# A change to a kernel

A Trainium2 kernel in raw Bass. Each change is traced through the code before it is run; then its result is given, and at the end why.

## The inputs

From the reference program:

~~~python
kernel_name = 'mk_gnn_resnorm_d4_gnn_r8_260f5a'
~~~

The reference program's inputs, by name, type and shape:

~~~text
x: float32 [1250, 512]
src: int32 [21250]
dst: int32 [21250]
edge_attr_4: float32 [21250, 4]
edge_attr_8: float32 [21250, 8]
L0_gnn_W_gat: float32 [512, 512]
L0_gnn_att_src: float32 [8, 64]
L0_gnn_att_dst: float32 [8, 64]
L0_gnn_gat_bias: float32 [512]
L0_gnn_bn_gamma: float32 [512]
L0_gnn_bn_beta: float32 [512]
L0_gnn_W_skip: float32 [512, 512]
L0_gnn_b_skip: float32 [512]
L1_gnn_W_up0: float32 [128, 128]
L1_gnn_W_up1: float32 [128, 128]
L1_gnn_W_mlp1: float32 [8, 64]
L1_gnn_W_mlp2: float32 [64, 64]
L1_gnn_W_mlp3: float32 [64, 64]
L1_gnn_W_mlp4: float32 [64, 512]
L1_gnn_W_out0: float32 [256, 128]
L1_gnn_W_out1: float32 [256, 128]
L2_gnn_W: float32 [512, 512]
L2_gnn_a: float32 [1024, 1]
L2_gnn_base_w: float32 [512, 512]
L2_gnn_spline_w: float32 [512, 512, 8]
L3_gnn_w: float32 [512, 1024]
~~~

## The kernel

This version passes the check below. Parts that the changes do not touch are left out, as marked.

~~~python
import numpy as np
import concourse.bass as bass
from concourse import mybir
from contextlib import ExitStack
N, D, E = 1250, 512, 21250
H, C = 8, 64
MUL, HID = 128, 64
NP, NB = 125, 10
KT = D // 128
EC = E // NP
GT = 4
GS = GT * 128
G = (E + NB * (GS - 1)) // GS
G += G % 2
RW = 16
R_DL, R_SRCF, R_SRCI, R_Y, R_F = 0, 1, 2, 4, 8
NEG = -1.0e30
SLOPE = 0.2
EPS = 1e-5
SB = 10
ROUNDS = EC // SB
NSPL = 8
STEP = 2.0 / 5
KAPPA = (1.0 / 6.0) ** (1.0 / 3.0)
SILU2 = 1.679177
WR = 5
LEAD = 2
POOL_P = (1, 4, 7)
assert NB % WR == 0 and G % 4 == 0
HB = NB // 2
assert NP * NB == N and NP * EC == E and ROUNDS * SB == EC and ROUNDS % 2 == 1
class Chain:
    def __init__(self, eng, sem):
        self.eng, self.sem, self.n, self.i, self.per, self.at = eng, sem, 0, None, 0, 0
    def link(self, ins):
        ins.then_inc(self.sem, 1)
        self.at += 1
        if self.i is None:
            self.n, self.at = self.n + self.at, 0
            self.eng.wait_ge(self.sem, self.n)
        else:
            self.eng.wait_ge(self.sem, self.i * self.per + (self.n + self.at))
    def trail(self, ins):
        ins.then_inc(self.sem, 1)
        self.at += 1
        self.eng.wait_ge(self.sem, (0 if self.i is None else self.i * self.per) + (self.n + self.at - 1))
    def enter(self, i, per):
        self.i, self.per, self.at = i, per, 0
    def leave(self, times):
        assert self.at == self.per, (self.at, self.per)
        self.n += times * self.per
        self.i, self.at = None, 0
def build(nc, a, out):
# ... lines 54 to 56 left out
    ALU = mybir.AluOpType
    ACT = mybir.ActivationFunctionType
    X = mybir.AxisListType.X
    ctx = ExitStack()
    with ctx:
        def sb(name, shape, dt=f32):
            return ctx.enter_context(nc.sbuf_tensor(name, shape, dt))
        def dram(name, shape, dt=f32):
            return nc.dram_tensor(name, shape, dt, kind="Internal").ap()
        def sem(name):
            return ctx.enter_context(nc.semaphore(name))
# ... lines 68 to 75 left out
        cnt_s = sb("cnt_s", [NP, NB, N], u16)
# ... lines 77 to 90 left out
        ARENA = 29550
        arena = sb("arena", [128, ARENA])
        def at(off, shape, dt=f32):
            size = int(np.prod(shape[1:]))
            words = size if dt in (f32, f32r, i32, u32) else (size + 1) // 2
            assert off + words <= ARENA
            v = arena[:shape[0], off:off + words]
            if dt != f32:
                v = v.bitcast(dt)
            if len(shape) == 3:
                v = v.rearrange("p (a b) -> p a b", a=shape[1])
            if len(shape) == 4:
                v = v.rearrange("p (a b c) -> p a b c", a=shape[1], b=shape[2])
            return v
        PS = ctx.enter_context(nc.psum_tensor("PS", [128, 8, 512], f32))
        o = [0]
        def nxt(shape, dt=f32):
            v = at(o[0], shape, dt)
            o[0] += int(np.prod(shape[1:]))
            return v
# ... lines 111 to 115 left out
        EMP = 54
# ... lines 117 to 127 left out
        h_sb = at(23120, [NP, NB, D])
# ... lines 129 to 144 left out
        nslot = sb("nslot", [128, 2])
        ohtmp = sb("ohtmp", [128, NP])
        cnt_ev = at(5600, [NP, 2, N], u16)
        nomask = at(13000, [NP, NB, N], bf16)
        as_b = at(2000, [NP, 2, N])
        junk = at(4600, [NP, 2, N], bf16)
        uvrow_sb = at(8000, [2 * H, N])
        UV = at(0, [NP, 2, 2, N])
        wt = at(5000, [NP, WR, N])
        cnt_pool = (at(11400, [NP, N]), at(18020, [NP, N]), at(28300, [NP, N]))
        OT = at(13000, [128, KT, N])
        hs = at(19300, [NP, NB, 3 * C])
        rrow = at(21400, [128, N])
        fT = at(5900, [2 * 8, 2, GS])
        hid = at(19300, [128, 2, 3, GS])
        w_m1, w_m2, w_m3 = sb("w_m1", [2 * 8, 128]), sb("w_m2", [128, 128]), sb("w_m3", [128, 128])
        fsl = sb("fsl", [128, 2, GT, 2 * 8])
        bnp = sb("bnp", [128, 3, KT])
        bst1 = sb("bst1", [128, KT, 5, 6])
# ... lines 164 to 234 left out
        s_e_ok = sem("s_e_ok")
# ... lines 236 to 247 left out
        s_h3_ok = sem("s_h3_ok")
        s_h3_out0 = sem("s_h3_out0")
        s_h3_out1 = sem("s_h3_out1")
        s_h3hi_ok = sem("s_h3hi_ok")
        s_h_cp = sem("s_h_cp")
        s_h_ps = sem("s_h_ps")
        s_head_free = sem("s_head_free")
        s_hid_ok = sem("s_hid_ok")
        s_hs_ok = sem("s_hs_ok")
        s_l2_agg = sem("s_l2_agg")
        s_l2_cp = sem("s_l2_cp")
        s_ln_sd = sem("s_ln_sd")
        s_ln_var = sem("s_ln_var")
        s_max_stage = sem("s_max_stage")
        s_min_ok = sem("s_min_ok")
        s_mlp_done = sem("s_mlp_done")
        s_mlp_ps = sem("s_mlp_ps")
        s_mt_cp = sem("s_mt_cp")
        s_mt_ps = sem("s_mt_ps")
        s_norm_ok = sem("s_norm_ok")
        s_nslot_ok = sem("s_nslot_ok")
        s_o_cp = sem("s_o_cp")
        s_o_ps = sem("s_o_ps")
        s_oh_ok = sem("s_oh_ok")
        s_oha_ok = sem("s_oha_ok")
        s_ohd_ok = sem("s_ohd_ok")
        s_out_done = sem("s_out_done")
        s_p2_ok = sem("s_p2_ok")
        s_p3_ok = sem("s_p3_ok")
        s_p_ok = sem("s_p_ok")
        s_pp_ok = sem("s_pp_ok")
        s_prefix_cp = sem("s_prefix_cp")
        s_prefix_ps = sem("s_prefix_ps")
        s_prod_ok = sem("s_prod_ok")
        s_pslot_ok = sem("s_pslot_ok")
        s_pv_done = sem("s_pv_done")
        s_q_ok = sem("s_q_ok")
        s_rec_in = sem("s_rec_in")
        s_rec_ok = sem("s_rec_ok")
        s_recs_clear = sem("s_recs_clear")
# ... lines 288 to 291 left out
        s_rows_ps = sem("s_rows_ps")
        s_rrow_ok = sem("s_rrow_ok")
        s_sa_ok = sem("s_sa_ok")
        s_scat_done = sem("s_scat_done")
# ... lines 296 to 357 left out
        def kview(w):
            return w.rearrange("(k p) n -> p k n", p=128)
        def bass_row(v, p):
            return v.rearrange("(a n) -> a n", a=1).to_broadcast([p, v.shape[0]])
        @block.sync
        def _(sp):
# ... lines 364 to 408 left out
            with sp.Fori(0, H // 2) as i:
                for par in range(2):
                    sp.wait_ge(s_uv_free, i * 2 + (par + 1))
                    for q in range(2):
                        sp.dma_start(UV[:, par, q, :], uv_rows[bass.ds(i * 2 + (par + q * H), 1), :].to_broadcast([NP, N]))\
                          .then_inc(s_uv_in0 if par == 0 else s_uv_in1, 16)
            sp.wait_ge(s_norm_ok, H // 2 + 1)
            sp.dma_start(w_up0, a["L1_gnn_W_up0"]).then_inc(s_w1_in, 16)
            sp.dma_start(w_up1, a["L1_gnn_W_up1"]).then_inc(s_w1_in, 16)
# ... lines 418 to 424 left out
            def load_h3(pair, par):
                for q in range(2):
                    sp.dma_start(h3[q * HID:(q + 1) * HID, par, :],
                                 h3_rows[bass.ds(pair, 1), par * HID:(par + 1) * HID, :].rearrange("q p n -> (q p) n"))\
                      .then_inc(s_h3_in0 if par == 0 else s_h3_in1, 16)
            def load_recs(pair, par):
                sp.dma_start(gld[:, par, :], recs.rearrange("(i g p t) k -> i g p (t k)", g=2, p=128, t=GT)
                             [bass.ds(pair, 1), par, :, :].rearrange("i p k -> (i p) k"))\
                  .then_inc(s_gld_in0 if par == 0 else s_gld_in1, 16)
# ... lines 434 to 467 left out
        def _(pool):
# ... lines 469 to 488 left out
            def scatter_round(j, sl, n_staged, n_out):
                sent = s_scattered0 if sl == 0 else s_scattered1
                if n_out is not None:
                    pool.wait_ge(sent, n_out)
                    pool.nop(nofuse=True)
                pool.tensor_copy(stage_pos[:, sl, :], pos[:, bass.ds(j * SB, SB)])
                pool.tensor_copy(stage_rec[:, sl, :, :], rec[:, bass.ds(j * SB, SB), :]).then_inc(s_staged, 1)
                pool.wait_ge(s_staged, n_staged)
                pool.nop(nofuse=True)
                for k in range(SB):
                    pool.indirect_dma_start(out=recs, out_offset=bass.IndirectOffsetOnAxis(stage_pos[:, sl, k:k + 1], 0),
                                            in_=stage_rec[:, sl, k, :], in_offset=None).then_inc(sent, 16)
# ... lines 501 to 507 left out
            with pool.Fori(0, G // 2) as i:
                for par in range(2):
                    pool.wait_ge(s_cnt_ps, i * 2 + (par + 1))
                    pool.tensor_copy(pslot[:, par, :], rec_sb[:, bass.ds(i * 2 + par, 1), :].rearrange("p a k -> p (a k)"))\
                        .then_inc(s_pslot_ok, 1)
                    pool.wait_ge(s_pslot_ok, i * 2 + (par + 1))
                    pool.nop(nofuse=True)
                    for k in range(GT - 1):
                        ins = pool.tensor_scalar(oh_dst[:, par * GT + k, 0:NP], iota_dst[:],
                                                 pslot[:, par, k * RW + R_DL:k * RW + R_DL + 1], None, ALU.is_equal)
                    ins.then_inc(s_ohd_ok, 1)
            with pool.Fori(0, G // 4) as i:
                for q in range(2):
                    pool.wait_ge(s_ft_ps, i * 2 + (q + 1))
                    for hf in range(2):
                        ins = pool.tensor_copy(fsl[:, q, :, hf * 8:hf * 8 + 8],
                                               rec_sb[:, bass.ds(i * 4 + (2 * q + hf), 1), :]
                                               .rearrange("p a (t k) -> p (a t) k", k=RW)[:, :, R_F:R_F + 8])
                    ins.then_inc(s_fs_ok, 1)
            pool.wait_ge(s_mlp_done, 1)
            pool.memset(hs[:, :, C:2 * C], 1.0)
            h5 = h_sb.rearrange("p b (h c) -> p b h c", h=H)
            for par in range(2):
                pool.tensor_copy(hs[:, :, par * 2 * C:par * 2 * C + C], h5[:, :, par, :]).then_inc(s_hs_ok, 1)
            def pool_head(h, par, fill, norm):
                for n, sblk in enumerate(POOL_P):
                    pool.wait_ge(s_e_ok, h * NB + (sblk + 1))
                    pool.nop(nofuse=True)
                    w = wt[:, sblk % WR, :]
                    pool.tensor_scalar(w, w, 1.0, None, ALU.min).then_inc(s_min_ok, 1)
                    pool.wait_ge(s_min_ok, h * len(POOL_P) + (n + 1))
                    pool.tensor_tensor(w, w, cnt_pool[n], ALU.mult).then_inc(s_pp_ok, 1)
                    if fill and n == 0:
                        pool.wait_ge(s_pv_done, h * NB + WR)
                        c0 = (1 - par) * 2 * C
                        pool.tensor_copy(hs[:, :, c0:c0 + C],
                                         h5[:, :, bass.ds(h + 1, 1), :].rearrange("p b h c -> p b (h c)")).then_inc(s_hs_ok, 1)
                if norm is not None:
                    normalise(norm)
            def normalise(i):
                pool.wait_ge(s_rrow_ok, i + 1)
                pool.nop(nofuse=True)
                o_i = OT[:, bass.ds(i, 1), :].rearrange("p a n -> p (a n)")
                nc.gpsimd.tensor_tensor(o_i, o_i, rrow, ALU.mult).then_inc(s_norm_ok, 1)
            pool_head(0, 0, False, None)
            with pool.Fori(0, H // 2 - 1) as i:
                pool_head(i * 2 + 1, 1, True, None)
                pool_head(i * 2 + 2, 0, True, i)
            pool_head(H - 1, 1, False, None)
            normalise(H // 2 - 1)
            for sl in range(2):
                pool.wait_ge(s_xup_out0 if sl == 0 else s_xup_out1, 16 * NB // 2)
            pool.wait_ge(s_acc_zero, 1)
            def gathers(par, n, n_in):
                pool.wait_ge(s_gld_in0 if par == 0 else s_gld_in1, n_in)
                pool.nop(nofuse=True)
                pool.tensor_copy(gidx[:, par, :], gld[:, par, :].bitcast(u32).rearrange("p (t k) -> p t k", k=RW)[:, :, R_SRCI])
                pool.tensor_copy(gslot[:, par, :], gld[:, par, :])\
                    .then_inc(s_gidx_ok, 1)
                pool.wait_ge(s_gidx_ok, n)
                pool.nop(nofuse=True)
                for k in range(GT):
                    pool.indirect_dma_start(out=ring[:, par * GT + k, :], out_offset=None, in_=xup,
                                            in_offset=bass.IndirectOffsetOnAxis(gidx[:, par, k:k + 1], 0))\
                        .then_inc(s_gath[par * GT + k], 16)
            def add_group(g, par):
                bv = pool.value_load(gblk[0:1, bass.ds(g, 1)], min_val=0, max_val=NB - 1)
                pool.wait_ge(s_gsum_ok, g + 3)
                pool.wait_ge(s_acc_free, g + 2)
                pool.nop(nofuse=True)
                d = acc[:, bass.ds(bv * 1024, 1024)]
                pool.tensor_tensor(d, gsum[:, par, :], d, ALU.add).then_inc(s_acc_free, 1)
# ... lines 580 to 593 left out
            for k in range(NB):
                pool.tensor_copy(cnt50[:, k, :], cnt_s[:, k, :]).then_inc(s_p3_ok, 1)
        @block.tensor
        def _(pe):
            t = nc.tensor
            def transposes(src, ready, done, copied, banks, copied0=0):
                for b in range(NB):
                    if ready is not None:
                        pe.wait_ge(*ready(b))
                    if b >= 2:
                        pe.wait_ge(copied, copied0 + b - 1)
                    for k in range(KT):
                        ins = t.transpose(PS[:, banks[b % 2], k * 128:k * 128 + NP], src(b, k), ident[:NP, :NP])
                    ins.then_inc(done, 1)
            def node_product(lhs, rhs, nk, done, copied, banks, cols=D):
                for b in range(NB):
                    if b >= 2:
                        pe.wait_ge(copied, b - 1)
                    for k in range(nk):
                        ins = t.matmul(PS[:NP, banks[b % 2], 0:cols], lhs(b, k), rhs(k), start=(k == 0), stop=(k == nk - 1))
                    ins.then_inc(done, 1)
            def blk_of(v):
                return lambda b, k: v[:, k, b * NP:(b + 1) * NP]
            def rows_product(w, nr, xt, done, b0):
                for q in range(3):
                    n0, n1 = q * 512, min(N, (q + 1) * 512)
                    for k in range(KT):
                        ins = t.matmul(PS[:nr, b0 + q, 0:n1 - n0], w[:, k, 0:nr], xt[:, k, n0:n1], start=(k == 0), stop=(k == KT - 1))
                    ins.then_inc(done, 1)
            def cols_product(w, nr, xt, done, bank):
                for b in range(NB):
                    for k in range(KT):
                        ins = t.matmul(PS[:NP, bank, b * nr:(b + 1) * nr], xt[:, k, b * NP:(b + 1) * NP], w[:, k, 0:nr],
                                       start=(k == 0), stop=(k == KT - 1))
                ins.then_inc(done, 1)
            def uv_transposes(src, nr, done, b0):
                for b in range(NB):
                    ins = t.transpose(PS[:nr, b0 + b // 4, (b % 4) * NP:(b % 4 + 1) * NP], src[:, b, 0:nr], ident[:NP, :NP])
                ins.then_inc(done, 1)
            pe.wait_ge(s_consts, 1)
            pe.wait_ge(s_tot_ok, 1)
            t.matmul(PS[:NP, 5, 0:NB], upper[:NP, :NP], tot, start=True, stop=True)
            t.matmul(PS[:, 5, 16:16 + NB], ones[:NP, 0:128], tot, start=True, stop=True).then_inc(s_prefix_ps, 1)
            pe.wait_ge(s_x_in, 16)
            transposes(lambda b, k: x_sb[:, b, k * 128:(k + 1) * 128], None, s_xt_ps, s_xt_cp, (6, 7))
# ... lines 639 to 673 left out
            def feat_transposes(n):
                for q in range(2):
                    pe.wait_ge(s_fs_ok, n + (q + 1))
                    for k in range(GT):
                        ins = t.transpose(PS[:16, 6 + q, k * 128:(k + 1) * 128], fsl[:, q, k, :], ident[:])
                    ins.then_inc(s_ft_ps, 1)
            def edge_layer(l, w, n, n3):
                for q in range(2):
                    if l == 0:
                        pe.wait_ge(s_ft_cp, n + (q + 1))
                    else:
                        pe.wait_ge(s_hid_ok, n3 + (2 * (l - 1) + q + 1))
                    t.matmul(PS[:, 4 + q, :], w[:], fT[:, q, :] if l == 0 else hid[:, q, l - 1, :], start=True, stop=True)\
                        .then_inc(s_mlp_ps, 1)
            def edge_layers(n, n3, ahead):
                edge_layer(0, w_m1, n, n3)
                edge_layer(1, w_m2, n, n3)
                if ahead:
                    feat_transposes(n + 2)
                edge_layer(2, w_m3, n, n3)
                for q in range(2):
                    pe.wait_ge(s_hid_ok, n3 + (4 + q + 1))
            feat_transposes(0)
            with pe.Fori(0, G // 4 - 1) as i:
                edge_layers(i * 2, i * 6, True)
            edge_layers(G // 2 - 2, (G // 2 - 2) * 3, False)
            pe.wait_ge(s_uv_ok, 1)
            uv_transposes(uv, 2 * H, s_uvt_ps, 0)
            pe.wait_ge(s_uvrow_ok, 1)
            with pe.Fori(0, H // 2) as i:
                for par in range(2):
                    pe.wait_ge(s_hs_ok, i * 2 + (par + 1))
                    pe.wait_ge(s_head_free, i * 2 + (par + 1))
                    for sblk in range(NB):
                        if sblk in POOL_P:
                            n_p = len(POOL_P)
                            pe.wait_ge(s_pp_ok, i * (2 * n_p) + (par * n_p + POOL_P.index(sblk) + 1))
                        else:
                            n_p = NB - len(POOL_P)
                            pe.wait_ge(s_p_ok, i * (2 * n_p) + (par * n_p + len([b for b in range(sblk) if b not in POOL_P]) + 1))
                        for q in range(3):
                            n0, n1 = q * 512, min(N, (q + 1) * 512)
                            ins = t.matmul(PS[:, 3 * par + q, 0:n1 - n0], hs[:, sblk, par * C:par * C + 2 * C],
                                           wt[:, sblk % WR, n0:n1], start=(sblk == 0), stop=(sblk == NB - 1))
                        ins.then_inc(s_pv_done, 1)
            def back(b):
                if b >= 2:
                    pe.wait_ge(s_o_cp, b - 1)
                for k in range(KT):
                    ins = t.transpose(PS[:NP, 6 + b % 2, k * 128:(k + 1) * 128], OT[:, k, b * NP:(b + 1) * NP], ident[:])
                ins.then_inc(s_o_ps, 1)
            def x1_transposes(b):
                pe.wait_ge(s_x_ok, b + 1)
                if b >= 2:
                    pe.wait_ge(s_xt1_cp, b - 1)
                for k in range(4):
                    src = x_sb[:, b, 0:MUL] if k == 0 else x_sb[:, b, MUL + k - 1:D:3]
                    ins = t.transpose(PS[:, 4 + b % 2, k * 128:k * 128 + NP], src, ident[:NP, :NP])
                ins.then_inc(s_xt1_ps, 1)
            def linear_up(b):
                pe.wait_ge(s_xt1_cp, b + 1)
                if b == 0:
                    pe.wait_ge(s_w1_in, 16 * 6)
                if b >= 2:
                    pe.wait_ge(s_xup_cp, b - 1)
                for k in range(4):
                    ins = t.matmul(PS[:NP, 2 + b % 2, k * MUL:(k + 1) * MUL], xT1[:, k, b * NP:(b + 1) * NP],
                                   w_up0 if k == 0 else w_up1, start=True, stop=True)
                ins.then_inc(s_xup_ps, 1)
# ... lines 743 to 752 left out
            def tpw(k, par):
                cols = slice(k * 128, (k + 1) * 128)
                t.matmul(PS[:, tpw_bank[k], :], h3r[:, par, cols], w4r[:, 0, :], start=True, stop=False)
                t.matmul(PS[:, tpw_bank[k], :], h3r[0:HID, par, cols], w4r[0:HID, 1, :], start=False, stop=True).then_inc(s_tpw_ps, 1)
            def scat(par, k):
                for q in range(2):
                    ins = t.matmul(PS[:NP, 2 + 2 * par + q, :], sel[:, par * GT + k, :], prod[:, k, q * 512:(q + 1) * 512],
                                   start=(k == 0), stop=(k == GT - 1))
                ins.then_inc(s_scat_done, 1)
# ... lines 762 to 775 left out
            def x2_transposes(b):
                pe.wait_ge(s_x_ok, NB + b + 1)
                if b >= 2:
                    pe.wait_ge(s_xt2_cp, b - 1)
                for k in range(KT):
                    ins = t.transpose(PS[:, 6 + b % 2, k * 128:k * 128 + NP], x_sb[:, b, k * 128:(k + 1) * 128], ident[:NP, :NP])
                ins.then_inc(s_xt2_ps, 1)
            def msg_transposes(b):
                if b >= 2:
                    pe.wait_ge(s_mt_cp, 2 * (b - 1))
                for c in range(8):
                    ins = t.transpose(PS[:, 2 * (b % 2) + c // 4, (c % 4) * 128:(c % 4) * 128 + NP],
                                      acc[:, b * 1024 + c * 128:b * 1024 + (c + 1) * 128], ident[:NP, :NP])
                    if c % 4 == 3:
                        ins.then_inc(s_mt_ps, 1)
# ... lines 791 to 816 left out
            def agg_part(w, b0, k):
                for q in range(3):
                    n0, n1 = q * 512, min(N, (q + 1) * 512)
                    ins = t.matmul(PS[:, b0 + q, 0:n1 - n0], w, P50[:, k, n0:n1], start=(k == 0), stop=(k == NB - 1))
                return ins
            def x_feat(k, f):
                return x_sb[:, k, f * 128:(f + 1) * 128]
# ... lines 824 to 834 left out
            def spline_step(slot, first, last):
                for b in range(HB):
                    for k in range(KT):
                        ins = t.matmul(PS[:NP, b, :], basis[:, slot, (k * HB + b) * NP:(k * HB + b + 1) * NP],
                                       w_sp[:, slot, k * D:(k + 1) * D], start=(first and k == 0), stop=(last and k == KT - 1),
                                       skip_group_check=True)
                ins.then_inc(s_sp_free, 1)
# ... lines 842 to 888 left out
        def _(act):
            A = nc.scalar.activation
            def ln_sqrt(layer, b):
                act.wait_ge(s_ln_var, (layer - 1) * NB + b + 1)
                A(rstd[:, b:b + 1], mv[:, b, 1:2], ACT.Sqrt, bias=epsc[:NP, :]).then_inc(s_ln_sd, 1)
            def evac_T(dst, done, copied, banks, layer=0, then=None):
                if layer:
                    ln_sqrt(layer, 0)
                for b in range(NB):
# ... lines 898 to 900 left out
                    A(dst[:, :, b * NP:(b + 1) * NP],
                      PS[:, banks[b % 2], :].rearrange("p (k n) -> p k n", k=KT)[:, :, 0:NP], ACT.Copy).then_inc(copied, 1)
                    if then and b >= 1:
                        then(b - 1)
                if then:
                    then(NB - 1)
            def evac_rows(dst, nr, done, copied, b0):
                for q in range(3):
                    n0, n1 = q * 512, min(N, (q + 1) * 512)
                    act.wait_ge(done, q + 1)
                    A(dst[:, n0:n1], PS[:nr, b0 + q, 0:n1 - n0], ACT.Copy).then_inc(copied, 1)
            def evac_uv(dst, nr, b0, ok, done):
                act.wait_ge(done, 1)
                for q in range(3):
                    n0, n1 = q * 4 * NP, min(N, (q + 1) * 4 * NP)
                    ins = A(dst[:, n0:n1], PS[:nr, b0 + q, 0:n1 - n0], ACT.Copy)
                ins.then_inc(ok, 1)
            evac_T(xT, s_xt_ps, s_xt_cp, (6, 7))
            for b in range(NB):
                act.wait_ge(s_h_ps, b + 1)
                A(h_sb[:, b, :], PS[:NP, 6 + b % 2, :], ACT.Copy).then_inc(s_h_cp, 1)
            evac_rows(rows16, 2 * H, s_rows_ps, s_rows_cp, 0)
            act.wait_ge(s_cols_ps, 1)
            A(sc[:].rearrange("p b n -> p (b n)"), PS[:NP, 3, 0:NB * 2 * H], ACT.Copy).then_inc(s_cols_cp, 1)
            def last_onehot(par, n, n3):
                act.wait_ge(s_pslot_ok, n)
                A(nslot[:, par:par + 1], pslot[:, par, 3 * RW + R_DL:3 * RW + R_DL + 1], ACT.Copy, scale=-1.0).then_inc(s_nslot_ok, 1)
                act.wait_ge(s_nslot_ok, n3 + 1)
                A(ohtmp[:], iota_dst[:], ACT.Abs, bias=nslot[:, par:par + 1]).then_inc(s_nslot_ok, 1)
                act.wait_ge(s_nslot_ok, n3 + 2)
                A(oh_dst[:, par * GT + GT - 1, 0:NP], ohtmp[:], ACT.Relu, scale=-1.0, bias=1.0).then_inc(s_oha_ok, 1)
                act.wait_ge(s_oha_ok, n)
            def counts_out(par, n):
                act.wait_ge(s_cnt_ps, n + 2)
                act.wait_ge(s_cnt_flushed, n)
                psv = PS[:NP, 3 * par:3 * par + 3, :].rearrange("p a n -> p (a n)")[:, 0:N]
                A(cnt_ev[:, par, :], psv, ACT.Copy).then_inc(s_cnt_left, 1)
            last_onehot(0, 1, 0)
            last_onehot(1, 2, 2)
# ... lines 940 to 955 left out
            def feat_in(n):
                for q in range(2):
                    act.wait_ge(s_ft_ps, n + (q + 3))
                    A(fT[:, q, :], PS[:16, 6 + q, :], ACT.Copy).then_inc(s_ft_cp, 1)
            def edge_silu(n, n3, n8, ahead):
                for l in range(3):
# ... lines 962 to 968 left out
                for q in range(2):
                    act.wait_ge(s_hid_ok, n3 + (4 + q + 1))
                    act.dma_start(h3_rows[bass.ds(n + q, 1), :, :].rearrange("q p n -> (q p) n"), hid[:, q, 2, :])\
                       .then_inc(s_h3_out0 if q == 0 else s_h3_out1, 16)
            feat_in(0)
            with act.Fori(0, G // 4 - 1) as i:
                edge_silu(i * 2, i * 6, i * 16, True)
            edge_silu(G // 2 - 2, (G // 2 - 2) * 3, 16 * (G // 4 - 1), False)
            act.wait_ge(s_h3_out0, 16 * (G // 4 + 1))
            act.wait_ge(s_h3_out1, 16 * (G // 4 + 1))
            act.sem_inc(s_mlp_done, 2)
            evac_uv(uvrow_sb, 2 * H, 0, s_uvrow_ok, s_uvt_ps)
            def evac_head(h, i, par):
                act.wait_ge(s_pv_done, h * NB + (NB + WR))
                num, den = par * C, C - par * C
                pv = PS[:, 3 * par:3 * par + 3, :].rearrange("p a n -> p (a n)")[:, 0:N]
                if par == 0:
                    act.wait_ge(s_norm_ok, i + 1)
                A(rrow[num:num + C, :], pv[den:den + C, :], ACT.Copy)
                A(OT[num:num + C, bass.ds(i, 1), :].rearrange("p a n -> p (a n)"), pv[num:num + C, :], ACT.Copy)\
                    .then_inc(s_head_free, 1)
            def act_head(h, par, before):
                for sblk in range(NB):
                    act.wait_ge(s_t_ok, h * NB + (sblk + 1))
                    A(wt[:, sblk % WR, :], wt[:, sblk % WR, :], ACT.Exp, bias=c2[:, par, sblk:sblk + 1]).then_inc(s_e_ok, 1)
                    if sblk == 2 and before is not None:
                        evac_head(*before)
            act_head(0, 0, None)
            with act.Fori(0, H // 2 - 1) as i:
                act_head(i * 2 + 1, 1, (i * 2, i, 0))
                act_head(i * 2 + 2, 0, (i * 2 + 1, i, 1))
            act_head(H - 1, 1, (H - 2, H // 2 - 1, 0))
            evac_head(H - 1, H // 2 - 1, 1)
            act.wait_ge(s_var_ok, 1)
            A(scl1[:], mv1[:, :, 1], ACT.Sqrt, bias=epsc[:, :]).then_inc(s_bnsd_ok, 1)
            act.wait_ge(s_bn_ok, 1)
            for k in range(KT):
                ins = A(OT[:, k, :], OT[:, k, :], ACT.Gelu, scale=scl1[:, k:k + 1], bias=shf1[:, k:k + 1])
            ins.then_inc(s_gelu_ok, 1)
            def xup_out(b):
                act.wait_ge(s_xup_ps, b + 1)
                if b >= 2:
                    act.wait_ge(s_xup_out0 if b % 2 == 0 else s_xup_out1, 16 * (b // 2))
                A(xup_st[:, b % 2, :], PS[:NP, 2 + b % 2, :], ACT.Copy, scale=float(MUL) ** -0.5).then_inc(s_xup_cp, 1)
            evac_T(xT1, s_xt1_ps, s_xt1_cp, (4, 5), 1, xup_out)
            def round_hidden(par, n):
                act.wait_ge(s_h3_in0 if par == 0 else s_h3_in1, n)
                A(h3r[:, par, :], h3[:, par, :], ACT.Copy).then_inc(s_h3hi_ok, 1)
            def scale_weights(i, par):
                act.wait_ge(s_gidx_ok, i * 2 + (par + 1))
# ... lines 1019 to 1030 left out
            def sums_out(g, par):
                act.wait_ge(s_scat_done, g * GT + 2 * GT)
                act.wait_ge(s_acc_free, g + 1)
                A(gsum[:, par, :], PS[:NP, 2 + 2 * par:4 + 2 * par, :].rearrange("p a n -> p (a n)"), ACT.Copy)\
                    .then_inc(s_gsum_ok, 1)
# ... lines 1036 to 1048 left out
            def x2_in(b):
                act.wait_ge(s_xt2_ps, b + 1)
                A(xT2[:, :, b * NP:(b + 1) * NP],
                  PS[:, 6 + b % 2, :].rearrange("p (k n) -> p k n", k=KT)[:, :, 0:NP], ACT.Copy).then_inc(s_xt2_cp, 1)
            for b in range(NB):
                for q in range(2):
# ... lines 1055 to 1073 left out
            act.wait_ge(s_cols2_ps, 1)
            A(sc[:, :, 0:2], PS[:NP, 3, 0:NB * 2].rearrange("p (b n) -> p b n", n=2), ACT.Copy).then_inc(s_cols2_cp, 1)
            evac_uv(uvrow2, 2, 0, s_uvrow2_ok, s_uvt2_ps)
            for k in range(NB):
# ... lines 1078 to 1081 left out
            for n, (b0, f) in enumerate(((0, 0), (3, 1), (0, 2), (0, 3))):
                act.wait_ge(s_l2_agg, n + 1 if f < 3 else 5)
                A(aggr[:, f, :], PS[:, b0:b0 + 3, :].rearrange("p a n -> p (a n)")[:, 0:N], ACT.Copy).then_inc(s_l2_cp, 1)
            HW = HB * NP
            for half in range(2):
                av = aggT[:, :, half * HW:(half + 1) * HW]
                def as3(v):
                    return v.rearrange("p (k n) -> p k n", k=KT)
# ... lines 1090 to 1100 left out
            def z_out(b):
                act.wait_ge(s_z_ps, b + 1)
                A(z_sb[:, b, :], PS[:NP, 5 + b % 2, :], ACT.Copy).then_inc(s_z_cp, 1)
            evac_T(xT3, s_xt3_ps, s_xt3_cp, (7, 7), 3, z_out)
            for b in range(NB):
                ln_sqrt(4, b)
        @block.vector
        def _(dve):
# ... lines 1109 to 1185 left out
            def onehots(g, par):
                dve.wait_ge(s_pslot_ok, g + 1)
                for k in range(GT):
                    r = pslot[:, par, k * RW:(k + 1) * RW]
                    ins = v.tensor_scalar(oh_src[:, par * GT + k, :], iota_src[:], r[:, R_SRCF:R_SRCF + 1], None, ALU.is_equal)
                ins.then_inc(s_oh_ok, 1)
            def flush_counts(g, par, ps_count):
                bv = dve.value_load(gblk[0:1, bass.ds(g, 1)], min_val=0, max_val=NB - 1)
                dve.wait_ge(s_cnt_left, ps_count + 2)
                dve.wait_ge(s_cnt_flushed, ps_count + 1)
                dstv = cnt_d[:, bass.ds(bv * N, N)]
                v.tensor_tensor(dstv, cnt_ev[:, par, :], dstv, ALU.add).then_inc(s_cnt_flushed, 1)
# ... lines 1198 to 1211 left out
            def make_mask(mk, cm, loops):
                link(v.tensor_scalar(mk, cm, 0.0, NEG, ALU.is_equal, ALU.mult))
                if loops:
                    for b in range(NB):
                        d = mk[:, b, b * NP:(b + 1) * NP]
                        ins = v.scalar_tensor_tensor(d, ident[:NP, :NP], 0.0, d, ALU.is_equal, ALU.mult)
                    link(ins)
            make_mask(nomask, cd, True)
            dve.wait_ge(s_cnts_cp, NB)
            def self_loops(op):
                for b in range(NB):
                    d = cnt_s[:, b, b * NP:(b + 1) * NP]
                    ins = v.tensor_tensor(d, d, ident[:NP, :NP], op)
                link(ins)
# ... lines 1226 to 1228 left out
            with dve.Fori(0, H // 2) as i:
                ch.enter(i, 2 * NB)
                for par in range(2):
                    dve.wait_ge(s_asb_in0 if par == 0 else s_asb_in1, i * 16 + 16)
                    for b in range(NB):
                        dve.nop(nofuse=True)
                        (link if b == NB - 1 else ch.trail)(
                             v.tensor_tensor_reduce(out=junk[:, b % 2, :], in0=nomask[:, b, :], in1=as_b[:, par, :], scale=1.0,
                                                    scalar=NEG, op0=ALU.add, op1=ALU.max, accum_out=mx1[:, b:b + 1]))
                    v.tensor_copy(mxh[:, bass.ds(i * 2 + par, 1), :].rearrange("p a b -> p (a b)"), mx1[:]).then_inc(s_asb_free, 1)
                    dve.wait_ge(s_asb_free, i * 2 + (par + 3))
            ch.leave(H // 2)
            dve.wait_ge(s_asb_free, 2 + H)
            dve.sem_inc(s_max_stage, 1)
            def softmax_terms(nh, center, neigh, mxv, guard):
                mt = at(18200, [NP, NB * nh]) if nh > 1 else at(27000, [NP, NB])
                mt3 = mt.rearrange("p (b h) -> p b h", h=nh)
                link(v.tensor_tensor(mt3, mxv, center, ALU.add))
                link(v.scalar_tensor_tensor(mt, mt, SLOPE, mt, ALU.mult, ALU.max))
                link(v.tensor_tensor(uv[:, :, 0:nh], center, mt3, ALU.subtract))
                link(v.scalar_tensor_tensor(uv[:, :, nh:2 * nh], center, SLOPE, mt3, ALU.mult, ALU.subtract))
                v.tensor_scalar(sc8[:, 0:nh, :], neigh, 1.0 - SLOPE, None, ALU.mult)
                link(v.tensor_scalar(sc2[:, 0:nh, :], neigh, SLOPE, None, ALU.mult))
            dve.wait_ge(s_mlp_done, 1)
            softmax_terms(H, sc[:, :, H:2 * H], sc[:, :, 0:H].rearrange("p b h -> p h b"),
                          mxh[:].rearrange("p h b -> p b h"), False)
            for n, sblk in enumerate(POOL_P):
                ins = v.tensor_copy(cnt_pool[n], cnt_s[:, sblk, :])
            link(ins)
            dve.sem_inc(s_uv_ok, 1)
            dve.sem_inc(s_uv_free, 2)
            dve.sem_inc(s_head_free, 2)
            dve.sem_inc(s_norm_ok, 1)
            dve.sem_inc(s_pv_done, WR)
            def t_tile(dst, U, V, cc, ok):
                v.scalar_tensor_tensor(dst, U, cc, V, ALU.add, ALU.max).then_inc(ok, 1)
            def p_tile(dst, e, cm, ok):
                v.scalar_tensor_tensor(dst, e, 1.0, cm, ALU.min, ALU.mult).then_inc(ok, 1)
            def first_step(h, i, par, sblk):
                if sblk == 0:
                    v.tensor_copy(c8[:, par, :], sc8[:, bass.ds(h, 1), :].rearrange("p a b -> p (a b)"))
                    link(v.tensor_copy(c2[:, par, :], sc2[:, bass.ds(h, 1), :].rearrange("p a b -> p (a b)")))
                    dve.wait_ge(s_uv_in0 if par == 0 else s_uv_in1, i * 32 + 32)
                dve.wait_ge(s_pv_done, h * NB + (sblk + 1))
                t_tile(wt[:, sblk % WR, :], UV[:, par, 0, :], UV[:, par, 1, :], c8[:, par, sblk:sblk + 1], s_t_ok)
            def recip(i):
                dve.wait_ge(s_head_free, i * 2 + 4)
                v.reciprocal(rrow, rrow).then_inc(s_rrow_ok, 1)
            def dve_head(h, i, par, last=False, rec=None):
                for sblk in range(NB):
                    if sblk + LEAD < NB:
                        first_step(h, i, par, sblk + LEAD)
                    elif not last:
                        first_step(h + 1, i + par, 1 - par, sblk + LEAD - NB)
                    if sblk not in POOL_P:
                        dve.wait_ge(s_e_ok, h * NB + (sblk + 1))
                        p_tile(wt[:, sblk % WR, :], wt[:, sblk % WR, :], cnt_s[:, sblk, :], s_p_ok)
                    if sblk + LEAD == NB:
                        dve.wait_ge(s_t_ok, h * NB + NB)
                        dve.sem_inc(s_uv_free, 1)
                    if sblk == 4 and rec is not None:
                        recip(rec)
            for sblk in range(LEAD):
                first_step(0, 0, 0, sblk)
            dve_head(0, 0, 0)
            with dve.Fori(0, H // 2 - 1) as i:
                ch.enter(i, 2)
                dve_head(i * 2 + 1, i, 1)
                dve_head(i * 2 + 2, i + 1, 0, rec=i)
            ch.leave(H // 2 - 1)
            dve_head(H - 1, H // 2 - 1, 1, last=True)
            def bn_part(k):
                for q in range(5):
                    ins = v.bn_stats(bst1[:, k, q, :], OT[:, k, q * (N // 5):(q + 1) * (N // 5)])
                return ins
            dve.wait_ge(s_norm_ok, H // 2)
            for k in range(KT - 1):
                bn_part(k)
            recip(H // 2 - 1)
            n_p = H * (NB - len(POOL_P))
            dve.wait_ge(s_p_ok, n_p)
            dve.wait_ge(s_pp_ok, H * len(POOL_P))
            dve.wait_ge(s_norm_ok, H // 2 + 1)
            self_loops(ALU.subtract)
            dve.wait_ge(s_bn_in, 48)
            link(bn_part(KT - 1))
            for k in range(KT):
                ins = v.bn_aggr(mv1[:, k, :], bst1[:, k, :, :].rearrange("p q n -> p (q n)"))
            ins.then_inc(s_var_ok, 1)
            dve.wait_ge(s_bnsd_ok, 1)
            link(v.reciprocal(scl1[:], scl1[:]))
# ... lines 1320 to 1324 left out
            def ln_stats(b):
                link(v.bn_stats(bst[:, b, :], x_sb[:, b, :]))
                v.bn_aggr(mv[:, b, :], bst[:, b, :]).then_inc(s_ln_var, 1)
            def layernorm(layer, add, had=0):
                n0 = (layer - 1) * NB
                for b in range(NB + 1):
                    if had <= b < NB:
                        add(b)
                        ln_stats(b)
                    if b >= 1:
                        dve.wait_ge(s_ln_sd, n0 + b)
                        link(v.reciprocal(rstd[:, b - 1:b], rstd[:, b - 1:b]))
                        v.tensor_scalar(x_sb[:, b - 1, :], x_sb[:, b - 1, :], mv[:, b - 1, 0:1], rstd[:, b - 1:b],
                                        ALU.subtract, ALU.mult).then_inc(s_x_ok, 1)
                dve.wait_ge(s_x_ok, n0 + NB)
            def add1(b):
                dve.wait_ge(s_o_ps, b + 1)
                v.tensor_tensor(x_sb[:, b, :], x_sb[:, b, :], PS[:NP, 6 + b % 2, :], ALU.add).then_inc(s_o_cp, 1)
                dve.wait_ge(s_o_cp, b + 1)
# ... lines 1344 to 1372 left out
            def split_hidden(par, n):
                dve.wait_ge(s_h3hi_ok, n)
                v.tensor_tensor(h3r[HID:128, par, :], h3[HID:128, par, :], h3r[HID:128, par, :].bitcast(f32), ALU.subtract)\
                    .then_inc(s_h3_ok, 1)
# ... lines 1377 to 1395 left out
            def add2(b):
                dve.wait_ge(s_y1_ps, b + 1)
                v.scalar_tensor_tensor(x_sb[:, b, 0:MUL], PS[:NP, 4 + b % 2, 0:MUL], oscale, x_sb[:, b, 0:MUL], ALU.mult, ALU.add)
                xv = x_sb[:, b, MUL:D].rearrange("p (u m) -> p m u", m=3)
                v.scalar_tensor_tensor(xv, PS[:NP, 4 + b % 2, MUL:D].rearrange("p (m u) -> p m u", m=3), oscale, xv,
                                       ALU.mult, ALU.add).then_inc(s_y1_cp, 1)
                dve.wait_ge(s_y1_cp, b + 1)
# ... lines 1403 to 1436 left out
            for half in range(2):
                with dve.Fori(0, NSPL // 2) as i:
                    ch.enter(i, 4)
                    for par in range(2):
                        slot = 1 - par
                        v.tensor_copy(cslot[:, par:par + 1], cen[:, bass.ds(i * 2 + par, 1)]).then_inc(s_cslot_ok, 1)
                        dve.wait_ge(s_sv_ok, i * 2 + (8 * half + par + 1))
                        v.tensor_scalar(sa, sv, 2 * KAPPA, 2 * KAPPA, ALU.min, ALU.subtract).then_inc(s_sa_ok, 1)
                        v.tensor_scalar(sbb, sv, KAPPA, KAPPA, ALU.min, ALU.subtract).then_inc(s_sa_ok, 1)
                        dve.wait_ge(s_sq2_ok, i * 4 + (16 * half + 2 * par + 1))
                        link(v.tensor_tensor(sa2, sa2, sa, ALU.mult))
# ... lines 1448 to 1459 left out
            def add3(b):
                v.tensor_tensor(x_sb[:, b, :], x_sb[:, b, :], PS[:NP, b - HB, :], ALU.add).then_inc(s_y2_cp, 1)
                dve.wait_ge(s_y2_cp, b + 1)
# ... lines 1463 to 1465 left out
            def add4(b):
                dve.wait_ge(s_y3_ps, b + 1)
                v.tensor_scalar(fin[:, b % 2, :], PS[:NP, b % 2, :], deg[:, b:b + 1], None, ALU.mult).then_inc(s_fin_ok, 1)
                dve.wait_ge(s_fin_ok, 2 * b + 1)
                v.tensor_tensor(fin[:, b % 2, :], fin[:, b % 2, :], PS[:NP, 4 + b % 2, :], ALU.add).then_inc(s_fin_ok, 1)
                dve.wait_ge(s_fin_ok, 2 * b + 2)
                v.scalar_tensor_tensor(x_sb[:, b, :], fin[:, b % 2, :], 0.0, x_sb[:, b, :], ALU.max, ALU.add).then_inc(s_y3_cp, 1)
                dve.wait_ge(s_y3_cp, b + 1)
            layernorm(4, add4)
_INS = ("x", "src", "dst", "edge_attr_4", "edge_attr_8", "L0_gnn_W_gat", "L0_gnn_att_src", "L0_gnn_att_dst",
# ... lines 1476 to 1478 left out
def kernel(**inputs):
# ... lines 1480 to 1492 left out
    for name, v in laid.items():
        v = _np.ascontiguousarray(v)
        arrays[f"in_{name}"] = v
        args[name] = nc.dram_tensor(f"in_{name}", v.shape, _mybir.dt.from_np(v.dtype), kind="ExternalInput").ap()
    out = nc.dram_tensor("out", (N, D), _mybir.dt.float32, kind="ExternalOutput").ap()
# ... lines 1498 to 1501 left out
~~~

## The check

Each version is built for the chip and then run in the instruction-level simulator with its race detector on. The run must end, and the outputs must be finite and agree with the reference within bounds. A version can fail by a data race, a semaphore race, a deadlock, NaN or inf, wrong values, a read of memory that it has not written, or a refusal by the build. The simulator fills memory that was never written with NaN and refuses most reads of bytes that still belong to an earlier tile.

## Change 1, to the kernel above

~~~diff
--- before.py
+++ after.py
@@ -25,7 +25,6 @@
 SILU2 = 1.679177
 WR = 5
 LEAD = 2
-POOL_P = (1, 4, 7)
 assert NB % WR == 0 and G % 4 == 0
 HB = NB // 2
 assert NP * NB == N and NP * EC == E and ROUNDS * SB == EC and ROUNDS % 2 == 1
@@ -151,7 +150,6 @@
         uvrow_sb = at(8000, [2 * H, N])
         UV = at(0, [NP, 2, 2, N])
         wt = at(5000, [NP, WR, N])
-        cnt_pool = (at(11400, [NP, N]), at(18020, [NP, N]), at(28300, [NP, N]))
         OT = at(13000, [128, KT, N])
         hs = at(19300, [NP, NB, 3 * C])
         rrow = at(21400, [128, N])
@@ -254,12 +252,12 @@
         s_head_free = sem("s_head_free")
         s_hid_ok = sem("s_hid_ok")
         s_hs_ok = sem("s_hs_ok")
+        s_hs1_ok = sem("s_hs1_ok")
         s_l2_agg = sem("s_l2_agg")
         s_l2_cp = sem("s_l2_cp")
         s_ln_sd = sem("s_ln_sd")
         s_ln_var = sem("s_ln_var")
         s_max_stage = sem("s_max_stage")
-        s_min_ok = sem("s_min_ok")
         s_mlp_done = sem("s_mlp_done")
         s_mlp_ps = sem("s_mlp_ps")
         s_mt_cp = sem("s_mt_cp")
@@ -275,7 +273,6 @@
         s_p2_ok = sem("s_p2_ok")
         s_p3_ok = sem("s_p3_ok")
         s_p_ok = sem("s_p_ok")
-        s_pp_ok = sem("s_pp_ok")
         s_prefix_cp = sem("s_prefix_cp")
         s_prefix_ps = sem("s_prefix_ps")
         s_prod_ok = sem("s_prod_ok")
@@ -525,36 +522,7 @@
                                                .rearrange("p a (t k) -> p (a t) k", k=RW)[:, :, R_F:R_F + 8])
                     ins.then_inc(s_fs_ok, 1)
             pool.wait_ge(s_mlp_done, 1)
-            pool.memset(hs[:, :, C:2 * C], 1.0)
-            h5 = h_sb.rearrange("p b (h c) -> p b h c", h=H)
-            for par in range(2):
-                pool.tensor_copy(hs[:, :, par * 2 * C:par * 2 * C + C], h5[:, :, par, :]).then_inc(s_hs_ok, 1)
-            def pool_head(h, par, fill, norm):
-                for n, sblk in enumerate(POOL_P):
-                    pool.wait_ge(s_e_ok, h * NB + (sblk + 1))
-                    pool.nop(nofuse=True)
-                    w = wt[:, sblk % WR, :]
-                    pool.tensor_scalar(w, w, 1.0, None, ALU.min).then_inc(s_min_ok, 1)
-                    pool.wait_ge(s_min_ok, h * len(POOL_P) + (n + 1))
-                    pool.tensor_tensor(w, w, cnt_pool[n], ALU.mult).then_inc(s_pp_ok, 1)
-                    if fill and n == 0:
-                        pool.wait_ge(s_pv_done, h * NB + WR)
-                        c0 = (1 - par) * 2 * C
-                        pool.tensor_copy(hs[:, :, c0:c0 + C],
-                                         h5[:, :, bass.ds(h + 1, 1), :].rearrange("p b h c -> p b (h c)")).then_inc(s_hs_ok, 1)
-                if norm is not None:
-                    normalise(norm)
-            def normalise(i):
-                pool.wait_ge(s_rrow_ok, i + 1)
-                pool.nop(nofuse=True)
-                o_i = OT[:, bass.ds(i, 1), :].rearrange("p a n -> p (a n)")
-                nc.gpsimd.tensor_tensor(o_i, o_i, rrow, ALU.mult).then_inc(s_norm_ok, 1)
-            pool_head(0, 0, False, None)
-            with pool.Fori(0, H // 2 - 1) as i:
-                pool_head(i * 2 + 1, 1, True, None)
-                pool_head(i * 2 + 2, 0, True, i)
-            pool_head(H - 1, 1, False, None)
-            normalise(H // 2 - 1)
+            pool.memset(hs[:, :, C:2 * C], 1.0).then_inc(s_hs1_ok, 1)
             for sl in range(2):
                 pool.wait_ge(s_xup_out0 if sl == 0 else s_xup_out1, 16 * NB // 2)
             pool.wait_ge(s_acc_zero, 1)
@@ -700,17 +668,13 @@
             pe.wait_ge(s_uv_ok, 1)
             uv_transposes(uv, 2 * H, s_uvt_ps, 0)
             pe.wait_ge(s_uvrow_ok, 1)
+            pe.wait_ge(s_hs1_ok, 1)
             with pe.Fori(0, H // 2) as i:
                 for par in range(2):
                     pe.wait_ge(s_hs_ok, i * 2 + (par + 1))
                     pe.wait_ge(s_head_free, i * 2 + (par + 1))
                     for sblk in range(NB):
-                        if sblk in POOL_P:
-                            n_p = len(POOL_P)
-                            pe.wait_ge(s_pp_ok, i * (2 * n_p) + (par * n_p + POOL_P.index(sblk) + 1))
-                        else:
-                            n_p = NB - len(POOL_P)
-                            pe.wait_ge(s_p_ok, i * (2 * n_p) + (par * n_p + len([b for b in range(sblk) if b not in POOL_P]) + 1))
+                        pe.wait_ge(s_p_ok, i * (2 * NB) + (par * NB + sblk + 1))
                         for q in range(3):
                             n0, n1 = q * 512, min(N, (q + 1) * 512)
                             ins = t.matmul(PS[:, 3 * par + q, 0:n1 - n0], hs[:, sblk, par * C:par * C + 2 * C],
@@ -987,17 +951,27 @@
                 A(rrow[num:num + C, :], pv[den:den + C, :], ACT.Copy)
                 A(OT[num:num + C, bass.ds(i, 1), :].rearrange("p a n -> p (a n)"), pv[num:num + C, :], ACT.Copy)\
                     .then_inc(s_head_free, 1)
-            def act_head(h, par, before):
+            h5 = h_sb.rearrange("p b (h c) -> p b h c", h=H)
+            def next_features(h, par):
+                act.wait_ge(s_pv_done, h * NB + WR)
+                c0 = (1 - par) * 2 * C
+                A(hs[:, :, c0:c0 + C], h5[:, :, bass.ds(h + 1, 1), :].rearrange("p b h c -> p b (h c)"), ACT.Copy)\
+                    .then_inc(s_hs_ok, 1)
+            def act_head(h, par, before, fill):
                 for sblk in range(NB):
                     act.wait_ge(s_t_ok, h * NB + (sblk + 1))
                     A(wt[:, sblk % WR, :], wt[:, sblk % WR, :], ACT.Exp, bias=c2[:, par, sblk:sblk + 1]).then_inc(s_e_ok, 1)
                     if sblk == 2 and before is not None:
                         evac_head(*before)
-            act_head(0, 0, None)
+                    if sblk == 4 and fill:
+                        next_features(h, par)
+            for par in range(2):
+                A(hs[:, :, par * 2 * C:par * 2 * C + C], h5[:, :, par, :], ACT.Copy).then_inc(s_hs_ok, 1)
+            act_head(0, 0, None, False)
             with act.Fori(0, H // 2 - 1) as i:
-                act_head(i * 2 + 1, 1, (i * 2, i, 0))
-                act_head(i * 2 + 2, 0, (i * 2 + 1, i, 1))
-            act_head(H - 1, 1, (H - 2, H // 2 - 1, 0))
+                act_head(i * 2 + 1, 1, (i * 2, i, 0), True)
+                act_head(i * 2 + 2, 0, (i * 2 + 1, i, 1), True)
+            act_head(H - 1, 1, (H - 2, H // 2 - 1, 0), False)
             evac_head(H - 1, H // 2 - 1, 1)
             act.wait_ge(s_var_ok, 1)
             A(scl1[:], mv1[:, :, 1], ACT.Sqrt, bias=epsc[:, :]).then_inc(s_bnsd_ok, 1)
@@ -1252,9 +1226,6 @@
             dve.wait_ge(s_mlp_done, 1)
             softmax_terms(H, sc[:, :, H:2 * H], sc[:, :, 0:H].rearrange("p b h -> p h b"),
                           mxh[:].rearrange("p h b -> p b h"), False)
-            for n, sblk in enumerate(POOL_P):
-                ins = v.tensor_copy(cnt_pool[n], cnt_s[:, sblk, :])
-            link(ins)
             dve.sem_inc(s_uv_ok, 1)
             dve.sem_inc(s_uv_free, 2)
             dve.sem_inc(s_head_free, 2)
@@ -1274,15 +1245,17 @@
             def recip(i):
                 dve.wait_ge(s_head_free, i * 2 + 4)
                 v.reciprocal(rrow, rrow).then_inc(s_rrow_ok, 1)
+                dve.wait_ge(s_rrow_ok, i + 1)
+                o_i = OT[:, bass.ds(i, 1), :].rearrange("p a n -> p (a n)")
+                v.tensor_tensor(o_i, o_i, rrow, ALU.mult).then_inc(s_norm_ok, 1)
             def dve_head(h, i, par, last=False, rec=None):
                 for sblk in range(NB):
                     if sblk + LEAD < NB:
                         first_step(h, i, par, sblk + LEAD)
                     elif not last:
                         first_step(h + 1, i + par, 1 - par, sblk + LEAD - NB)
-                    if sblk not in POOL_P:
-                        dve.wait_ge(s_e_ok, h * NB + (sblk + 1))
-                        p_tile(wt[:, sblk % WR, :], wt[:, sblk % WR, :], cnt_s[:, sblk, :], s_p_ok)
+                    dve.wait_ge(s_e_ok, h * NB + (sblk + 1))
+                    p_tile(wt[:, sblk % WR, :], wt[:, sblk % WR, :], cnt_s[:, sblk, :], s_p_ok)
                     if sblk + LEAD == NB:
                         dve.wait_ge(s_t_ok, h * NB + NB)
                         dve.sem_inc(s_uv_free, 1)
@@ -1305,9 +1278,7 @@
             for k in range(KT - 1):
                 bn_part(k)
             recip(H // 2 - 1)
-            n_p = H * (NB - len(POOL_P))
-            dve.wait_ge(s_p_ok, n_p)
-            dve.wait_ge(s_pp_ok, H * len(POOL_P))
+            dve.wait_ge(s_p_ok, H * NB)
             dve.wait_ge(s_norm_ok, H // 2 + 1)
             self_loops(ALU.subtract)
             dve.wait_ge(s_bn_in, 48)
~~~

### Trace

1. The hunks, in the diff's order.
- `POOL_P` and the three `cnt_pool` views (arena 11400, 18020, 28300) go.
- `s_hs1_ok` is added; `s_min_ok` and `s_pp_ok` go.
- Pool keeps only `pool.memset(hs[:, :, C:2 * C], 1.0)`, now with an increment of `s_hs1_ok`. Its feature copies, min/mult tiles and `normalise` go.
- PE gains `pe.wait_ge(s_hs1_ok, 1)`, and every block waits on `s_p_ok`.
- ACT gains `h5`, `next_features`, two initial `hs` copies and the `fill` argument.
- DVE loses the `cnt_pool` copies and their `link`. `recip` also multiplies `OT` by `rrow`, and `p_tile` runs for all ten blocks. The closing wait becomes `s_p_ok >= H * NB`.

2. Count of `s_p_ok`. DVE issues one `p_tile` per block: 10 per head, 80 in all. PE waits `i*20 + par*10 + sblk + 1`: first trip 1, head 3 block 4 gives 20+10+5 = 35, last 60+10+10 = 80. Each value is the running count of that tile, and one engine makes all the increments. The counts agree.

3. Does every block still get the right arithmetic? Pool computed min(w, 1) * `cnt_pool[n]`, a copy of `cnt_s[:, sblk, :]`. DVE now computes `(e min 1.0) * cnt_s[:, sblk, :]`, as it already did for the other seven blocks. The in-place write follows `dve.wait_ge(s_e_ok, h*NB + sblk + 1)`, so ACT's exp has landed. Values are equal.

4. Slot reuse in `wt`. `first_step` waits `s_pv_done >= h*NB + sblk + 1`, with 5 preloaded. For head 0 block 5 that is 6, so PE has finished block 0 of the same slot. For head 7 block 9 it is 80, so 75 blocks are done, and the tile reused is number 74. Closed.

5. `hs` before the first matmul. Columns 64..127 come from the Pool memset, covered by `s_hs1_ok >= 1`. Columns 0..63 and 128..191 come from ACT, with `s_hs_ok` reaching 1 and 2. Head 0 reads columns 0..127 after count 1, head 1 reads 64..191 after count 2. All the bytes are written and waited for.

6. Can ACT's first `hs` copies hit live data? `hs` spans 19300..21220 and `hid` spans 19300..22372. ACT has waited for `s_h3_out0` and `s_h3_out1`, so the DMA reads of `hid` are over. Its last hidden layer followed PE's use of the earlier ones through `s_hid_ok` and the MLP chain. Part of `edge_silu` is left out; but `s_mlp_done`, which was Pool's only guard for the same writes, is raised by ACT itself at that point. Anything older in this range had to be gone before `hid` was written. The copies come after `evac_uv`, still later. Memset and copies touch disjoint columns.

7. ACT now reads `h_sb`, which ACT wrote itself from PSUM. Is there a completion wait between? The writes increment `s_h_cp`, and ACT then waits on its own later results: `act.wait_ge(s_nslot_ok, n3 + 1)` follows an activation issued after them. The Trainium skill's tensor engine page describes the ACT queue as strict FIFO, and this wait needs a later ACT instruction to have completed. Reads of `h_sb` come long after. Its range 23120..28240 is disjoint from `hs`, `rrow`, `wt` and `OT`.

8. The refill. `next_features(h, par)` runs after exp of block 4 in heads 1 to 6 and loads head h+1 at `c0 = (1 - par) * 2 * C`. Head 1: loads head 2 into columns 0..63 and waits `s_pv_done >= 15`, so head 0's ten blocks are done. PE in head 1 reads 64..191, which is disjoint. Head 2: loads head 3 into 128..191 after 25, while PE reads 0..127. Head 6 loads head 7; the largest index is 7. `s_hs_ok` is 2 + 6 = 8, and PE's last wait is 3*2+2 = 8. No access overlaps.

9. Deadlock through the refill? Its `s_pv_done` value equals what `evac_head` waited for two blocks earlier in the same head: for h = 1, 0*10 + 15 = 15. It adds no new dependency. PE needs the refill only for head h+1. DVE's first tiles of head h+1 reuse slots that PE frees within head h. Progress continues.

10. `recip` as changed. Trip i waits `s_head_free >= 2i + 4`. With 2 preloaded, that means both heads 2i and 2i+1 are evacuated. The reciprocal increments `s_rrow_ok` to i+1, DVE waits for i+1, then multiplies `OT[:, i]`. Counts are 1, 2, 3 in the loop and 4 at the end. The same-engine read-after-write has its semaphore.

11. Does moving the multiply make a cycle? DVE in head 2i+2 blocks at block 4 until ACT's `evac_head(2i+1)` after exp of block 2. That exp needs a tile DVE has already issued. The evacuation needs PE to finish head 2i+1, whose products DVE has all issued, whose features are loaded, and whose `s_head_free` wait of 2i+2 is met by heads up to 2i-1. ACT's even evacuation in turn waits `s_norm_ok >= i + 1`, the multiply of trip i-1, issued earlier in head 2i. For head 6 that is 4 = 1 preload + 3. No cycle forms.

12. `rrow` reuse: ACT's next write waits on `s_norm_ok`, incremented by the multiply that reads `rrow`. ACT writes `OT[:, i+1]`, a different 1250 words from the multiply's.

13. After the loop, DVE waits `s_norm_ok >= 4` before the first three `bn_part` calls, and 5 before the last. SP's wait is also 5. That fifth increment follows `s_head_free` 10, thus all evacuations and all matmuls; ACT's refills precede the last evacuation in ACT's queue. SP's weight loads remain protected.

14. Removed `link(ins)` after the `cnt_pool` copies. `s_uv_ok` is then raised by the sequencer. Are `uv`, `sc2` and `sc8` complete? `softmax_terms` ends with `link(v.tensor_scalar(sc2...))`; it is the last DVE instruction and waits for completion, and `sc8` precedes it in the FIFO. Covered.

15. Pool runs ahead after the memset to `s_xup_out0/1 >= 80`. Those DMAs follow ACT's `xup_out`, after GELU, normalisation and layer norm, so the gather phase cannot begin over live GAT tiles. `ch.enter(i, 2)` still sees two links per trip, since the new wait in `recip` does not use the chain. The multiply is SBUF-only fp32 and the ACT copies are SBUF with at most three dimensions; both are legal.

16. Forecast: no fault is met. The riskiest new access is ACT's refill of `hs` beside PE's reads; `act.wait_ge(s_pv_done, h * NB + WR)` closes it. Residual doubt lies in the left-out lines only.

Verdict before the run: it passes the check (chance of passing: 92 in 100).

### Result

The version passed the check. It also gave the right result on a Trainium2 chip.

## Why change 1 passed

A near version failed with a semaphore race:

~~~text
SemaphoreRace: Activation (I-3068) increments semaphore 148:s_hs_ok from 2 to 3 and is not ordered after PE (I-1500)'s wait for it >= 2, which can be met by Pool (I-676) (incremented it to 2) and also by this update: on hardware the wait may pass after either.
~~~

From that version to this one:

~~~diff
--- before.py
+++ after.py
@@ -253,4 +253,5 @@
         s_hid_ok = sem("s_hid_ok")
         s_hs_ok = sem("s_hs_ok")
+        s_hs1_ok = sem("s_hs1_ok")
         s_l2_agg = sem("s_l2_agg")
         s_l2_cp = sem("s_l2_cp")
@@ -522,8 +523,5 @@
                     ins.then_inc(s_fs_ok, 1)
             pool.wait_ge(s_mlp_done, 1)
-            pool.memset(hs[:, :, C:2 * C], 1.0)
-            h5 = h_sb.rearrange("p b (h c) -> p b h c", h=H)
-            for par in range(2):
-                pool.tensor_copy(hs[:, :, par * 2 * C:par * 2 * C + C], h5[:, :, par, :]).then_inc(s_hs_ok, 1)
+            pool.memset(hs[:, :, C:2 * C], 1.0).then_inc(s_hs1_ok, 1)
             for sl in range(2):
                 pool.wait_ge(s_xup_out0 if sl == 0 else s_xup_out1, 16 * NB // 2)
@@ -671,4 +669,5 @@
             uv_transposes(uv, 2 * H, s_uvt_ps, 0)
             pe.wait_ge(s_uvrow_ok, 1)
+            pe.wait_ge(s_hs1_ok, 1)
             with pe.Fori(0, H // 2) as i:
                 for par in range(2):
@@ -967,4 +966,6 @@
                     if sblk == 4 and fill:
                         next_features(h, par)
+            for par in range(2):
+                A(hs[:, :, par * 2 * C:par * 2 * C + C], h5[:, :, par, :], ACT.Copy).then_inc(s_hs_ok, 1)
             act_head(0, 0, None, False)
             with act.Fori(0, H // 2 - 1) as i:
~~~

The easiest place to break was the counting semaphore `s_hs_ok`, because the `hs` refills moved from Pool to ACT. The rule, taken from the message, is that a wait must not be satisfiable by two updates that nothing orders.

The near version kept the first two feature copies on Pool while ACT made the refills. ACT's first refill waits only for `s_pv_done` at 1*10+5 = 15, which means head 0's ten products are done. PE's wait for `s_hs_ok` >= 2 stands after those products and may not have run yet. So Pool's increment to 2 and ACT's increment to 3 could each meet it, as the message reports. Nothing printed orders ACT's refill after Pool's second copy either. By the code, ACT's update could have arrived before that copy landed and let head 1 read unfinished columns 128..191 (not run).

The passing version moves the two copies to ACT: `A(hs[:, :, par * 2 * C:par * 2 * C + C], h5[:, :, par, :], ACT.Copy).then_inc(s_hs_ok, 1)`. Now all eight increments come from one queue, which the Trainium skill's TensorE page ("TensorE: Matmul & The Clock Gate") describes as strict FIFO for ScalarE. Count 2 therefore means both first copies are done. Pool's remaining write of ones has its own semaphore, `s_hs1_ok`, which PE waits for before the loop.

The trace in hindsight. The forecast was right. Steps 5 and 8 carry it: columns 0..63 and 128..191 come from ACT, the ones from Pool under `s_hs1_ok`, and the counts end at 2 + 6 = 8. What is missing is the deciding property: step 2 notes for `s_p_ok` that "one engine makes all the increments", but no step says or tests this for `s_hs_ok`, nor asks whether ACT's third increment could meet PE's wait for 2. Step 6 rests partly on the left-out part of `edge_silu`. The result settles its doubt about older data under `hs`, and the chip run gave the right result as well.

To carry over. When part of a buffer's fills moves to another engine, list every instruction that increments its counting semaphore. If two engines increment it, check that the later update is ordered after the earlier one or after each wait it could also meet.
